# Depthwise-convolution MLP block followed by a windowed nearest-neighbour graph convolution

A Trainium2 kernel in raw Bass, and a series of changes to it. Each change is traced through the code, then its result is given.

The first phase runs a 7x7 depthwise convolution channel by channel: the sync engine loads image rows into `xrow` and filter bands into `toep`, four buffers deep, the tensor engine multiplies them, and the scalar and vector engines empty the banks into `cvo`, which the sync engine stores to `conv_d`. The second phase takes 56 steps of layer norm, a GELU MLP and a residual, and stores `x1_d`. The third phase projects each 8x8 window, picks neighbours by distance, gathers them with `onehot` matrices on the tensor engine, reduces, and adds a last residual. Each engine has its own instruction stream, and counting semaphores alone order one engine against another. The gpsimd engine opens with memsets of the padded buffers and reports their progress through `zeroed`.

## The inputs

The reference program's inputs, by name, type and shape:

~~~text
x: float32 [32, 24, 56, 56]
L0_conv_conv_w: float32 [24, 1, 7, 7]
L0_conv_conv_b: float32 [24]
L0_conv_ln_g: float32 [24]
L0_conv_ln_b: float32 [24]
L0_conv_w1: float32 [24, 96]
L0_conv_b1: float32 [96]
L0_conv_w2: float32 [96, 24]
L0_conv_b2: float32 [24]
L0_conv_layer_scale: float32 [24, 1, 1]
L1_conv_fc1_w: float32 [24, 24]
L1_conv_fc1_b: float32 [24]
L1_conv_fc1_s: float32 [24]
L1_conv_fc1_t: float32 [24]
L1_conv_ew: float32 [48, 48]
L1_conv_eb: float32 [48]
L1_conv_es: float32 [48]
L1_conv_et: float32 [48]
L1_conv_fc2_w: float32 [24, 48]
L1_conv_fc2_b: float32 [24]
L1_conv_fc2_s: float32 [24]
L1_conv_fc2_t: float32 [24]
~~~

## The kernel

This version passes the check below. Parts that the changes do not touch are left out, as marked.

~~~python
import concourse.bass as bass
import concourse.mybir as mybir
from contextlib import ExitStack
B, C, HW = 32, 24, 56
F = 4 * C
O = 2 * C
KS = 7
PAD = KS // 2
WS = 8
NN = WS * WS
NB = 8
NBP = 3
IMG = HW * HW
CHAN = C * IMG
G = 4
Q = B // (2 * G)
SR = WS
L = SR * HW
NS = HW // SR
NI = Q * NS
NSTEP = 2 * NI
WX = HW // WS
NBLK = 4
LB = L // NBLK
NU = NI * WX
W2 = HW // 2
NSH = (KS + 1) // 2
NCB = 4
ICH = B // 2
KC = 64 + HW
ZL = 2 * HW - 1
NEG = -16384.0
TAKEN = 2.0 ** 100
COLS = {}
# ... lines 35 to 44 left out
NCOL = _at
def build(nc, x, zfilt, params, out):
    F32, BF = mybir.dt.float32, mybir.dt.bfloat16
    ALU, ACT = mybir.AluOpType, mybir.ActivationFunctionType
    ctx = ExitStack()
    with ctx:
        def sb(name, shape, dt=F32):
            return ctx.enter_context(nc.sbuf_tensor(name, shape, dt))
        def sem(name):
            return ctx.enter_context(nc.semaphore(name))
        def at_least(eng, s, count):
            if isinstance(count, int) and count <= 0:
                return
            eng.wait_ge(s, count)
        conv_d = nc.dram_tensor("conv_d", (C, 2, HW, B, W2), F32, kind="Internal").ap()
        x1_d = nc.dram_tensor("x1_d", (NI, G, 2 * C, L), F32, kind="Internal").ap()
        par = sb("par", [128, NCOL])
        def P(name):
            a, n = COLS[name]
            return par[:, a:a + n]
        toep = [sb(f"toep{i}", [KC, NSH, KC]) for i in range(NCB)]
        xrow = [sb(f"xrow{i}", [KC, B, HW + 2 * PAD]) for i in range(NCB)]
        NBUF = 4
        ht = sb("ht", [128, NBUF, L])
# ... lines 69 to 110 left out
        slot = sb("slot", [128, 2, G, NN], BF)
        onehot = sb("onehot", [128, 2, G, NB, NN], BF)
        pb = sb("pb", [128, 2, 3, G, 2 * O], BF)
        red = sb("red", [2 * O, 2, 2, G, NN])
        red9 = sb("red9", [2 * O, 2, G, NN])
        qs = sb("qs", [2 * O, 2, G, NN])
        hq = sb("hq", [2 * O, 2, G, NN])
        gg = sb("gg", [2 * O, 2, G, NN])
        og = sb("og", [2 * O, 2, G, SR, WX, WS])
        bank = ctx.enter_context(nc.psum_tensor("bank", [128, 8, 512], F32))
        par_in, zeroed, mhalf_set, ready, lnb_dot, wq_set = sem("par_in"), sem("zeroed"), sem("mhalf_set"), sem("ready"), sem("lnb_dot"), sem("wq_set")
        conv_in = [sem(f"conv_in{i}") for i in range(NCB)]
        conv_dup = sem("conv_dup")
        conv_mm = sem("conv_mm")
        conv_evac_a, conv_evac_v = sem("conv_evac_a"), sem("conv_evac_v")
        conv_out = [sem(f"conv_out{i}") for i in range(NCB)]
        h_in = [sem(f"h_in{i}") for i in range(NBUF)]
        x_in = [sem(f"x_in{i}") for i in range(NBUF)]
        x1_out = [sem(f"x1_out{i}") for i in range(NBUF)]
        ctr_d, var_d, mm1_d, mm2_d = sem("ctr_d"), sem("var_d"), sem("mm1_d"), sem("mm2_d")
        sq_d, gelu_d, ve_d, pow_d, hn_d, x1_dn = (sem("sq_d"), sem("gelu_d"), sem("ve_d"), sem("pow_d"), sem("hn_d"),
                                                  sem("x1_dn"))
        hcs_d, rse_d, rb_d = sem("hcs_d"), sem("rse_d"), sem("rb_d")
        s = {}
        for name in ("fc1_mm", "y_done", "ysq_done", "norm_mm", "nv_done", "rn_done", "rne_done", "rn_mm", "rnt_done", "xa_done", "xasq_done",
                     "half_mm", "xb_done", "xam_done", "dist_mm", "p_mm", "hi_done", "res1_mm", "mid_done", "res2_mm", "lo_done", "t8_done",
                     "mark_done", "mt_mm", "mts_done", "slot_mm", "slot_done", "onehot_done", "onehot_pool", "gat_mm",
                     "red_done", "self_mm", "node_done", "q_done", "addq_done",
                     "geg_done", "og_done", "fc2_mm", "fc2_out", "fin_done"):
            s[name] = sem("g_" + name)
        x1t_in = [sem(f"x1t_in{i}") for i in range(2)]
        x1r_in = [sem(f"x1r_in{i}") for i in range(2)]
        final_out = [sem(f"final_out{i}") for i in range(2)]
        CL = ICH * W2
        block = ctx.enter_context(nc.Block())
        @block.sync
        def _(sp):
            sp.dma_start(par[:, :], params).then_inc(par_in, 16)
            sp.wait_ge(zeroed, 1)
            def load_channel(c, b):
                sp.dma_start(xrow[b][0:HW, :, PAD:PAD + HW], x[:, c, :, :].rearrange("b h w -> h b w")
                             ).then_inc(conv_in[b], 16)
                for pi, po, s0, kx0 in ((0, 0, 0, 0), (1, 1, 0, 0), (1, 0, 0, 1), (0, 1, 1, 1)):
                    src = zfilt[c, kx0:KS, 0:HW]
                    n = (KS - kx0 + 1) // 2
                    band = bass.AP(tensor=src.tensor, offset=src.offset, ap=[[1, HW], [2 * ZL, n], [1, HW]])
                    sp.dma_start(toep[b][64 * pi:64 * pi + HW, s0:s0 + n, 64 * po:64 * po + HW], band
                                 ).then_inc(conv_in[b], 16)
            def store_channel(c, b):
                sp.wait_ge(conv_evac_a, c + 1)
                sp.wait_ge(conv_evac_v, c + 1)
                for p in range(2):
                    sp.dma_start(conv_d[c, p, :, :, :].rearrange("h b v -> h (b v)"), cvo[b][64 * p:64 * p + HW, :]
                                 ).then_inc(conv_out[b], 16)
            for b in range(NCB):
                load_channel(b, b)
            with sp.Fori(0, C // NCB - 1) as j:
                for b in range(NCB):
                    sp.wait_ge(conv_mm, NCB * j + (b + 1))
                    load_channel(NCB * j + (NCB + b), b)
                    store_channel(NCB * j + b, b)
            for b in range(NCB):
                store_channel(C - NCB + b, b)
            for b in range(NCB):
                sp.wait_ge(conv_out[b], 32 * (C // NCB))
            sp.wait_ge(zeroed, 2)
            def load_h(m, r):
                i, u = m // 2, r % 2
                q, st = i // NS, i % NS
                at_least(sp, ctr_d, m - NBUF + 1)
                for g in range(G):
                    sp.dma_start(ht[32 * g:32 * g + C, r, :].rearrange("c (p h v) -> c p h v", p=2, v=W2),
                                 conv_d[:, :, bass.ds((NS - 1) * SR - SR * st, SR), 8 * q + 2 * g + u, :]
                                 ).then_inc(h_in[r], 16)
            def load_x(m, r):
                i, u = m // 2, r % 2
                q, st = i // NS, i % NS
                at_least(sp, x1_dn, m - NBUF + 1)
                for g in range(G):
                    sp.dma_start(xt[32 * g:32 * g + C, r, :],
                                 x[8 * q + 2 * g + u, :, bass.ts(st, SR), :].rearrange("c h w -> c (h w)")
                                 ).then_inc(x_in[r], 16)
            def store_step(m, r):
                i, u = m // 2, r % 2
                sp.wait_ge(x1_dn, m + 1)
                for g in range(G):
                    sp.dma_start(x1_d[i, g, u * C:(u + 1) * C, :], x1o[32 * g:32 * g + C, r, :]).then_inc(x1_out[r], 16)
            for r in range(NBUF):
                load_h(r, r)
            for r in range(NBUF):
                load_x(r, r)
            for r in range(NBUF):
                load_h(NBUF + r, r)
            with sp.Fori(0, NSTEP // NBUF - 2) as j:
                for r in range(NBUF):
                    store_step(NBUF * j + r, r)
# ... lines 207 to 211 left out
            def load_iter(i, b):
                at_least(sp, s["fc1_mm"], 2 * (i - 1))
                for g in range(G):
                    sp.dma_start(x1t[32 * g:32 * g + C, b, :, :],
                                 x1_d[i, g, :, :].rearrange("(u c) l -> c u l", u=2)).then_inc(x1t_in[b], 16)
            def load_res(i, b):
                at_least(sp, s["fin_done"], 2 * (i - 1))
                for h in range(2):
                    sp.dma_start(x1r[64 * h:64 * h + 2 * C, b, :, :],
                                 x1_d[i, h:G:2, :, :].rearrange("g p l -> p g l")).then_inc(x1r_in[b], 16)
            def store_iter(i, b):
                q, st = i // NS, i % NS
                sp.wait_ge(s["fin_done"], 2 * (i + 1))
                for h in range(2):
                    for gp in range(2):
                        dst = out[bass.ds(8 * q + 4 * gp + 2 * h, 2), :, bass.ts(st, SR), :]
                        sp.dma_start(dst.rearrange("b c h w -> (b c) (h w)"), outs[64 * h:64 * h + 2 * C, b, gp, :]
                                     ).then_inc(final_out[b], 16)
            for r in range(NBUF):
                sp.wait_ge(x1_out[r], 16 * G * (NSTEP // NBUF - 1))
            sp.wait_ge(ctr_d, NSTEP)
            for b in range(2):
                load_iter(b, b)
# ... lines 235 to 239 left out
            for r in range(NBUF):
                sp.wait_ge(x1_out[r], 16 * G * (NSTEP // NBUF))
            with sp.Fori(0, NI // 2 - 2) as j:
                for b in range(2):
                    load_iter(2 * j + (b + 3), 1 - b)
                    store_iter(2 * j + b, b)
                    load_res(2 * j + (b + 2), b)
            load_iter(NI - 1, 1)
            for b in range(2):
                store_iter(NI - 4 + b, b)
                load_res(NI - 2 + b, b)
            for b in range(2):
                store_iter(NI - 2 + b, b)
            for b in range(2):
                sp.wait_ge(final_out[b], 64 * (NI // 2))
        @block.gpsimd
        def _(pool):
            for b in range(NCB):
                nc.gpsimd.memset(toep[b][:, :, :], 0.0)
                last = nc.gpsimd.memset(xrow[b][:, :, :], 0.0)
            last.then_inc(zeroed, 1)
            nc.gpsimd.memset(mhalf[:, :], -0.5).then_inc(mhalf_set, 1)
            nc.gpsimd.memset(rse[:, :, :, :, :], 0.0)
            nc.gpsimd.memset(rne[:, :, :, :], 1.0)
            for t in (ht, xt):
                last = nc.gpsimd.memset(t[:, :, :], 0.0)
            last.then_inc(zeroed, 1)
            nc.gpsimd.memset(xam[:, :, :, :, :, :], 0.0)
            nc.gpsimd.memset(pb[:, :, :, :, :], 0.0).then_inc(zeroed, 1)
            pool.wait_ge(mhalf_set, 1)
            def inv_std(m):
                pool.wait_ge(ve_d, m + 1)
                at_least(pool, rse_d, m)
                nc.gpsimd.tensor_tensor(rs[:, :], ve[:, :], mhalf[0:LB, 0:NBLK * G], ALU.pow).then_inc(pow_d, 1)
            inv_std(0)
            with pool.Fori(1, NSTEP) as m:
                inv_std(m)
            def inv_norm(i):
                pool.wait_ge(s["nv_done"], i + 1)
                at_least(pool, s["rne_done"], i)
                nc.gpsimd.tensor_tensor(rn[:, :], nv[:, :], mhalf[:, :], ALU.pow).then_inc(s["rn_done"], 1)
            def add_q(n, k):
                pool.wait_ge(s["q_done"], n + 1)
                pool.wait_ge(s["node_done"], n + 1)
                at_least(pool, s["geg_done"], n)
                nc.gpsimd.tensor_tensor(hq[:, :, :, :].rearrange("p h g i -> p h (g i)"),
                                        red9[:, :, :, :].rearrange("p h g i -> p h (g i)"),
                                        qs[:, k, :, :].rearrange("p g i -> p (g i)").unsqueeze(1).broadcast_to(
                                            [2 * O, 2, G * NN]), ALU.add).then_inc(s["addq_done"], 1)
            def some_onehot(n, k):
                for t in range(NB - NBP, NB):
                    last = nc.gpsimd.tensor_scalar(onehot[:, k, :, t, :], slot[:, k, :, :], float(t + 1 - 99), None,
                                                   ALU.is_equal)
                last.then_inc(s["onehot_pool"], 1)
            def scale_y(i, b, k):
                lo, hi = ((0, 4), (4, WX))[k]
                pool.wait_ge(s["rnt_done"], 2 * i + (k + 1))
                nc.gpsimd.tensor_tensor(xa[:, b, lo:hi, :, :].rearrange("p w u i -> p (w u i)"),
                                        rnt[:, lo:hi, :, :].rearrange("p w u i -> p (w u i)"),
                                        yb[:, b, lo:hi, :, :].rearrange("p w u i -> p (w u i)"), ALU.mult
                                        ).then_inc(s["xa_done"], 1)
            def add_x(i, b, old, gp):
                if gp == 0:
                    pool.wait_ge(x1r_in[b], 32 * (old + 1))
                pool.wait_ge(s["fc2_out"], 2 * i + (gp + 1))
                nc.gpsimd.tensor_tensor(outs[:, b, gp, :], outs[:, b, gp, :], x1r[:, b, gp, :], ALU.add
                                        ).then_inc(s["fin_done"], 1)
            def pool_slot(n, i, j, r, add=True, ahead1=True, pre=True, post=True):
                wx, b = r % WX, r // WX
                if pre and wx == 2:
                    scale_y(i + 1, (b + 1) % 2, 0)
                if ahead1 and NBP:
                    pool.wait_ge(s["slot_done"], n + 2)
                if add:
                    add_q(n - 1, (r + 1) % 2)
                if pre and wx == 2:
                    scale_y(i + 1, (b + 1) % 2, 1)
                if ahead1 and NBP:
                    some_onehot(n + 1, (r + 1) % 2)
                if pre and wx == 0:
# ... lines 320 to 326 left out
            for n in range(3 * WX):
                pool_slot(n, n // WX, (n - WX) // (2 * WX), n % (2 * WX), add=n > 0, post=n >= WX)
            with pool.Fori(1, NI // 2 - 1) as j:
                for r in range(WX, 3 * WX):
                    pool_slot(2 * WX * j + r, 2 * j + r // WX, j, r % (2 * WX))
# ... lines 332 to 337 left out
        def _(act):
            act.wait_ge(par_in, 16)
            def conv_leave(j, b):
                act.wait_ge(conv_mm, NCB * j + (b + 1))
                at_least(act, conv_out[b], 32 * j)
                nc.scalar.activation(cvo[b][:, 0:CL], bank[0:KC, 2 * b, 0:CL], ACT.Identity,
                                     bias=P("conv_b")[0:KC, bass.ds(NCB * j + b, 1)], scale=1.0
                                     ).then_inc(conv_evac_a, 1)
            for b in range(NCB):
                conv_leave(0, b)
            with act.Fori(1, C // NCB) as j:
                for b in range(NCB):
                    conv_leave(j, b)
            def square(m, r):
                act.wait_ge(ctr_d, m + 1)
                nc.scalar.activation(sq[:, :], bank[:, 0, 0:L], ACT.Square).then_inc(sq_d, 1)
                at_least(act, hn_d, m - NBUF + 1)
                nc.scalar.copy(hcs[:, r % NBUF, :], bank[:, 0, 0:L]).then_inc(hcs_d, 1)
            def gelu(m, r):
                for t in range(3):
                    act.wait_ge(mm1_d, 3 * m + (t + 1))
                    nc.scalar.activation(gl[:, t, :], bank[:, 3 + t, 0:L], ACT.Gelu, bias=b1s[:, t:t + 1], scale=1.0
                                         ).then_inc(gelu_d, 1)
            act.wait_ge(ready, 1)
            act.wait_ge(zeroed, 3)
            for m in range(3):
                square(m, m)
            for m in range(NBUF):
                square(m + 3, m + 3)
                gelu(m, m)
            with act.Fori(1, NSTEP // NBUF - 1) as j:
                for r in range(NBUF):
                    square(NBUF * j + (r + 3), r + 3)
                    gelu(NBUF * j + r, r)
            for m in range(NSTEP - NBUF, NSTEP):
                if m + 3 < NSTEP:
                    square(m + 3, m + 3)
                gelu(m, m)
            def make_y(i, b):
                for u in range(2):
                    act.wait_ge(s["fc1_mm"], 2 * i + (u + 1))
                    nc.scalar.activation(yb[:, b, :, u, :], bank[:, 6 + u, 0:L].rearrange("p (w i) -> p w i", w=WX), ACT.Identity, bias=c1[:, 0:1],
                                         scale=P("s1")).then_inc(s["y_done"], 1)
            def square_y(i, b):
                act.wait_ge(s["y_done"], 2 * (i + 1))
                nc.scalar.activation(sq2[:, :], yb[:, b, :, :, :].rearrange("p w u i -> p (w u i)"), ACT.Square).then_inc(s["ysq_done"], 1)
            def square_xa(i, b):
                act.wait_ge(s["xa_done"], 2 * (i + 1))
                nc.scalar.activation(sq2[:, :], xa[:, b, :, :, :].rearrange("p w u i -> p (w u i)"), ACT.Square).then_inc(s["xasq_done"], 1)
            def take_norm(i, k):
                lo, hi = ((0, 4), (4, WX))[k]
                act.wait_ge(s["rn_mm"], 2 * i + (k + 1))
                nc.scalar.copy(rnt[:, lo:hi, :, :].rearrange("p w u i -> p (w u i)"),
                               bank[:, 6 + k, 0:(hi - lo) * 2 * NN]).then_inc(s["rnt_done"], 1)
            def take_xb(i, b, u):
                act.wait_ge(s["half_mm"], 2 * i + (u + 1))
                nc.scalar.copy(xb[:, b, :, :, :].rearrange("p w u i -> p (w u i)")[:, u * L:(u + 1) * L],
                               bank[:, 6 + u, 0:L]).then_inc(s["xb_done"], 1)
            def spread_xa(i, b, g):
                at_least(act, s["dist_mm"], WX * (i - 1))
                nc.scalar.copy(xam[32 * g:32 * g + 32, b, :, :, g, :].rearrange("p w u i -> p (w u) i"),
                               xa[32 * g:32 * g + 32, b, :, :, :].rearrange("p w u i -> p (w u) i")
                               ).then_inc(s["xam_done"], 1)
            def fc2_leave(i, b, old, gp):
                act.wait_ge(s["fc2_mm"], 2 * (2 * i + (gp + 1)))
                if gp == 0:
                    at_least(act, final_out[b], 64 * old)
                nc.scalar.activation(outs[:, b, gp, :], bank[:, 6 + gp, 0:L], ACT.Identity, bias=c2[:, 0:1], scale=1.0
                                     ).then_inc(s["fc2_out"], 1)
            def split(n, k, part, waits, done):
                act.wait_ge(waits, n + 1)
                src = bank[:, 3, 0:G * O].rearrange("p (g o) -> p g o", g=G)
                for u in range(2):
                    last = nc.scalar.copy(pb[64 * u:64 * u + 64, k, part, :, u * O:(u + 1) * O],
                                          src[64 * u:64 * u + 64, :, :])
                last.then_inc(done, 1)
            def act_slot(n, i, j, r, gather=True, add=True, ahead1=True, ahead2=True, pre=True, post=True, early=True):
# ... lines 415 to 423 left out
                if ahead2:
                    act.wait_ge(s["mt_mm"], n + 3)
                    nc.scalar.copy(mts[:, :], bank[:, 4, 0:G * NN]).then_inc(s["mts_done"], 1)
                if ahead1:
# ... lines 428 to 432 left out
                if add:
                    act.wait_ge(s["addq_done"], n)
                    at_least(act, s["og_done"], n - 1)
                    nc.scalar.activation(gg[:, :, :, :], hq[:, :, :, :], ACT.Gelu, bias=gb[0:2 * O, 0:1], scale=1.0
                                         ).then_inc(s["geg_done"], 1)
                if gather:
                    act.wait_ge(s["self_mm"], n + 1)
                    at_least(act, s["addq_done"], n - 1)
                    nc.scalar.copy(qs[:, r % 2, :, :].rearrange("p g i -> p (g i)"), bank[0:2 * O, 5, G * NN:2 * G * NN]
                                   ).then_inc(s["q_done"], 1)
                if ahead2:
                    act.wait_ge(s["slot_mm"], n + 3)
                    at_least(act, s["onehot_done"], n + 1)
                    if NBP:
                        at_least(act, s["onehot_pool"], n + 1)
                    nc.scalar.copy(slot[:, r % 2, :, :].rearrange("p g i -> p (g i)"), bank[:, 4, G * NN:2 * G * NN]
                                   ).then_inc(s["slot_done"], 1)
# ... lines 450 to 471 left out
            for n in range(3 * WX):
                act_slot(n, n // WX, (n - WX) // (2 * WX), n % (2 * WX), add=n > 0, post=n >= WX)
            with act.Fori(1, NI // 2 - 2) as j:
                for r in range(WX, 3 * WX):
                    act_slot(2 * WX * j + r, 2 * j + r // WX, j, r % (2 * WX))
            for n in range(NU - 3 * WX, NU):
                i = n // WX
                act_slot(n, i, (i - 1) // 2, n % (2 * WX), ahead1=n + 1 < NU, ahead2=n + 2 < NU, pre=i + 1 < NI,
                         early=i + 2 < NI)
            act_slot(NU, NI, 0, 0, gather=False, ahead1=False, ahead2=False, pre=False, post=False)
            for gp in range(2):
                fc2_leave(NI - 1, 1, NI // 2 - 1, gp)
        @block.vector
        def _(dve):
            dve.wait_ge(par_in, 16)
            def duplicate(j, b):
                dve.wait_ge(conv_in[b], 80 * (j + 1))
                nc.vector.tensor_copy(xrow[b][64:64 + HW, :, 0:HW + 2 * PAD - 1], xrow[b][0:HW, :, 1:HW + 2 * PAD]
                                      ).then_inc(conv_dup, 1)
            def conv_leave(j, b):
                dve.wait_ge(conv_mm, NCB * j + (b + 1))
                at_least(dve, conv_out[b], 32 * j)
                nc.vector.tensor_scalar(cvo[b][:, CL:2 * CL], bank[0:KC, 2 * b + 1, 0:CL],
                                        P("conv_b")[0:KC, bass.ds(NCB * j + b, 1)], None, ALU.add
                                        ).then_inc(conv_evac_v, 1)
            for b in range(NCB):
                duplicate(0, b)
            conv_leave(0, 0)
            with dve.Fori(1, C // NCB) as j:
                for b in range(NCB):
                    duplicate(j, b)
                    if b < NCB - 1:
                        conv_leave(j - 1, b + 1)
                    else:
                        conv_leave(j, 0)
            for b in range(1, NCB):
                conv_leave(C // NCB - 1, b)
            dve.wait_ge(lnb_dot, 1)
            nc.vector.tensor_tensor(b1s[:, :], bank[:, 6, 0:3], P("b1"), ALU.add)
            nc.vector.tensor_scalar(w1g[:, :, :].rearrange("p t m -> p (t m)"), P("w1"), P("ln_g"), None, ALU.mult)
            for t in range(3):
                nc.vector.tensor_tensor(w2s[:, t, :], P("w2")[:, 128 * t:128 * t + 128], P("ls_row"), ALU.mult)
            nc.vector.tensor_tensor(b2s[:, :], P("b2"), P("ls"), ALU.mult)
            nc.vector.scalar_tensor_tensor(c1[:, :], P("b1f"), P("s1"), P("t1"), ALU.mult, ALU.add)
            nc.vector.tensor_tensor(wp[:, :].rearrange("p (g o) -> p g o", g=G), P("wb").rearrange("p (g o) -> p g o", g=G),
                                    P("es_row").unsqueeze(1).broadcast_to([128, G, O]), ALU.mult)
            wqf = wq[:, :, :, :].rearrange("p g u m -> p (g u m)")
            nc.vector.tensor_tensor(wqf, P("wa_q"), P("wb_q"), ALU.subtract).then_inc(wq_set, 1)
            dve.wait_ge(wq_set, 1)
            wqv = wq[:, :, :, :].rearrange("p g u (v o) -> p (g u v) o", v=2)
            nc.vector.tensor_tensor(wqv, wqv, P("es_row").unsqueeze(1).broadcast_to([128, 4 * G, O]), ALU.mult)
            nc.vector.scalar_tensor_tensor(gb[:, :], P("eb"), P("es"), P("et"), ALU.mult, ALU.add)
            nc.vector.tensor_tensor(f2[:, :], P("fc2"), P("s2_row"), ALU.mult)
            nc.vector.scalar_tensor_tensor(c2[:, :], P("b2f"), P("s2"), P("t2"), ALU.mult, ALU.add)
            nc.vector.tensor_copy(identb[:, :], P("ident"))
            nc.vector.tensor_scalar(nidentb[:, :], P("ident"), -1.0, None, ALU.mult)
            nc.vector.tensor_scalar(unmark[:, :], P("ident"), 1.0 / TAKEN, None, ALU.mult)
            nc.vector.tensor_copy(prefb[:, :], P("prefix"))
            nc.vector.tensor_copy(negb[:, :, :], P("negi").unsqueeze(1).broadcast_to([128, G, NN]))
            nc.vector.tensor_copy(i2b[:, :], P("i2")).then_inc(ready, 1)
            dve.wait_ge(ready, 1)
            dve.wait_ge(zeroed, 2)
            def add_eps(m):
                dve.wait_ge(var_d, m + 1)
                at_least(dve, pow_d, m)
                nc.vector.tensor_scalar(ve[:, :], bank[0:LB, 2, 0:NBLK * G], 1e-5, None, ALU.add).then_inc(ve_d, 1)
            def spread_std(m, r):
                dve.wait_ge(pow_d, m + 1)
                at_least(dve, rb_d, m - 1)
                nc.vector.tensor_copy(rse[:, r % 2, :, :, 0:C].rearrange("p k g c -> p (k g) c"),
                                      rs[:, :].unsqueeze(2).broadcast_to([LB, NBLK * G, C])).then_inc(rse_d, 1)
            def normalise(m, r):
                dve.wait_ge(rb_d, m + 1)
                dve.wait_ge(hcs_d, m + 1)
                at_least(dve, mm1_d, 3 * (m - 1))
                nc.vector.tensor_tensor(hn[:, r % 2, :], bank[:, 1, 0:L], hcs[:, r % NBUF, :], ALU.mult
                                        ).then_inc(hn_d, 1)
            def residual(m, r, old):
                dve.wait_ge(mm2_d, m + 1)
                dve.wait_ge(x_in[r % NBUF], 16 * G * (old + 1))
                at_least(dve, x1_out[r % NBUF], 16 * G * old)
                nc.vector.scalar_tensor_tensor(x1o[:, r % NBUF, :], bank[:, 6 + r % 2, 0:L], b2s[:, 0:1],
                                               xt[:, r % NBUF, :], ALU.add, ALU.add).then_inc(x1_dn, 1)
            def mlp_slot(m, r, old, first=False):
                end = NSTEP if isinstance(m, int) else 1 << 30
                now = m if isinstance(m, int) else 0
                if not first:
                    residual(m - 1, (r - 1) % NBUF, old)
                if now + 2 < end:
                    spread_std(m + 2, r)
                if now + 1 < end:
                    normalise(m + 1, r + 1)
                if now + 3 < end:
                    add_eps(m + 3)
# ... lines 566 to 573 left out
            mlp_slot(NBUF, 0, 0)
            with dve.Fori(1, NSTEP // NBUF - 1) as j:
                for r in range(1, NBUF + 1):
                    mlp_slot(NBUF * j + r, r, j)
# ... lines 578 to 580 left out
            def norms(i):
                dve.wait_ge(s["norm_mm"], i + 1)
                at_least(dve, s["rn_done"], i)
                nc.vector.tensor_scalar(nv[:, :], bank[:, 6, 0:WX * G], 1e-24, None, ALU.max).then_inc(s["nv_done"], 1)
            def spread_norm(i):
                dve.wait_ge(s["rn_done"], i + 1)
                at_least(dve, s["rn_mm"], i)
                nc.vector.tensor_copy(rne[:, :, :, 0:C].rearrange("p w g c -> p (w g) c"),
                                      rn[:, :].unsqueeze(2).broadcast_to([128, WX * G, C])).then_inc(s["rne_done"], 1)
            def dist_of(t):
                return bank[:, 2, t * NN:(t + 1) * NN]
            def top8(k):
                for t in range(G):
                    nc.vector.max(t8[:, G * k + t, :], dist_of(t)).then_inc(s["t8_done"], 1)
            def mark8(n, k):
                for t in range(G):
                    nc.vector.match_replace(marked[:, k, t, :], t8[:, G * k + t, :], dist_of(t), TAKEN
                                            ).then_inc(s["mark_done"], 1)
            def make_onehot(n, k):
                dve.wait_ge(s["slot_done"], n + 1)
                for t in range(NB - NBP):
                    last = nc.vector.tensor_scalar(onehot[:, k, :, t, :], slot[:, k, :, :], float(t + 1 - 99), None,
                                                   ALU.is_equal)
                last.then_inc(s["onehot_done"], 1)
            def reduce(n, k, g, top8s=0):
                dve.wait_ge(s["gat_mm"], G * n + (g + 1))
                src = bank[0:2 * O, g % 2, :].rearrange("p (k i) -> p i k", k=NB)
                for h, op in enumerate((ALU.max, ALU.min)):
                    if h == 1:
                        at_least(dve, s["t8_done"], top8s)
                    nc.vector.tensor_reduce(red[:, k, h, g, :], src, axis=mybir.AxisListType.X, op=op
                                            ).then_inc(s["red_done"], 1)
            def with_self(n, k):
                dve.wait_ge(s["q_done"], n + 1)
                dve.wait_ge(s["red_done"], 2 * G * (n + 1))
                at_least(dve, s["addq_done"], n)
                for h, op in enumerate((ALU.max, ALU.min)):
                    last = nc.vector.tensor_tensor(red9[:, h, :, :].rearrange("p g i -> p (g i)"),
                                                   red[:, k, h, :, :].rearrange("p g i -> p (g i)"),
                                                   bank[0:2 * O, 5, 0:G * NN], op)
                last.then_inc(s["node_done"], 1)
            def best(n, i, wx, b, first):
                dve.wait_ge(s["geg_done"], n + 1)
                if wx == 0 and not first:
                    dve.wait_ge(s["fc2_mm"], G * (i - 1))
                nc.vector.tensor_tensor(og[:, b, :, :, wx, :],
                                        gg[:, 0, :, :].rearrange("p g (r c) -> p g r c", c=WS),
                                        gg[:, 1, :, :].rearrange("p g (r c) -> p g r c", c=WS), ALU.max
                                        ).then_inc(s["og_done"], 1)
# ... lines 630 to 662 left out
            for n in range(3 * WX):
                dve_slot(n, n // WX, n % (2 * WX), first=n < 2 * WX)
            with dve.Fori(1, NI // 2 - 1) as j:
                for r in range(WX, 3 * WX):
                    dve_slot(2 * WX * j + r, 2 * j + r // WX, r % (2 * WX))
# ... lines 668 to 673 left out
        def _(pe):
            mm = nc.tensor.matmul
            def conv_channel(j, b):
                pe.wait_ge(conv_dup, NCB * j + (b + 1))
                at_least(pe, conv_evac_a, NCB * j + (b - NCB + 1))
                at_least(pe, conv_evac_v, NCB * j + (b - NCB + 1))
                for sh in range(NSH):
                    for ch in range(2):
                        last = mm(bank[0:KC, 2 * b + ch, 0:CL].rearrange("p (b v) -> p b v", v=W2), toep[b][:, sh, :],
                                  xrow[b][:, ICH * ch:ICH * (ch + 1), 2 * sh:2 * sh + HW - 1:2],
                                  start=sh == 0, stop=sh == NSH - 1)
                last.then_inc(conv_mm, 1)
            for b in range(NCB):
                conv_channel(0, b)
            with pe.Fori(1, C // NCB) as j:
                for b in range(NCB):
                    conv_channel(j, b)
            pe.wait_ge(par_in, 16)
            pe.wait_ge(conv_evac_v, C)
            pe.wait_ge(conv_evac_a, C)
            for t in range(3):
                last = mm(bank[:, 6, t:t + 1], P("w1")[:, 128 * t:128 * t + 128], P("ln_b"), start=True, stop=True)
            last.then_inc(lnb_dot, 1)
            pe.wait_ge(ready, 1)
            pe.wait_ge(zeroed, 2)
            def centre(m, r, old):
                pe.wait_ge(h_in[r % NBUF], 16 * G * (old + 1))
                at_least(pe, hcs_d, m)
                mm(bank[:, 0, 0:L].rearrange("c (h v p) -> c h v p", p=2, v=W2), P("center"),
                   ht[:, r % NBUF, :].rearrange("c (p h v) -> c h v p", p=2, v=W2)[:, ::-1, :, :], start=True, stop=True
                   ).then_inc(ctr_d, 1)
            def variance(m):
                pe.wait_ge(sq_d, m + 1)
                at_least(pe, ve_d, m)
                for k in range(NBLK):
                    last = mm(bank[0:LB, 2, G * k:G * k + G], sq[:, LB * k:LB * k + LB], P("mean4"), start=True, stop=True)
                last.then_inc(var_d, 1)
            def turn_std(m, r):
                pe.wait_ge(rse_d, m + 1)
                at_least(pe, hn_d, m)
                for k in range(NBLK):
                    last = mm(bank[:, 1, LB * k:LB * k + LB], rse[:, r % 2, k, :, :].rearrange("p g c -> p (g c)"),
                              P("ident")[0:LB, 0:LB], start=True, stop=True)
                last.then_inc(rb_d, 1)
            def expand(m, r):
                pe.wait_ge(hn_d, m + 1)
                for t in range(3):
                    at_least(pe, gelu_d, 3 * (m - 1) + (t + 1))
                    mm(bank[:, 3 + t, 0:L], w1g[:, t, :], hn[:, r % 2, :], start=True, stop=True).then_inc(mm1_d, 1)
            def contract(m, r):
                at_least(pe, x1_dn, m - 1)
                for t in range(3):
                    pe.wait_ge(gelu_d, 3 * m + (t + 1))
                    last = mm(bank[:, 6 + r % 2, 0:L], w2s[:, t, :], gl[:, t, :], start=t == 0, stop=t == 2)
                last.then_inc(mm2_d, 1)
            def mlp_slot(m, r, j, first=False):
                end = NSTEP if isinstance(m, int) else 1 << 30
                now = m if isinstance(m, int) else 0
                if not first:
                    contract(m - 1, r - 1)
                if now + 3 < end:
                    centre(m + 3, r + 3, j + (r + 3) // NBUF)
                expand(m, r)
                if now + 1 < end:
                    turn_std(m + 1, r + 1)
                if now + 3 < end:
                    variance(m + 3)
            for m in range(3):
                centre(m, m, 0)
                variance(m)
            turn_std(0, 0)
            for m in range(NBUF):
                mlp_slot(m, m, 0, first=m == 0)
            with pe.Fori(1, NSTEP // NBUF - 1) as j:
                for r in range(NBUF):
                    mlp_slot(NBUF * j + r, r, j)
            for r in range(NBUF):
                mlp_slot(NSTEP - NBUF + r, r, NSTEP // NBUF - 1)
            contract(NSTEP - 1, NSTEP - 1)
            pe.wait_ge(x1_dn, NSTEP)
            pe.wait_ge(zeroed, 3)
            def fc1(i, b, old, u):
                if u == 0:
                    pe.wait_ge(x1t_in[b], 64 * (old + 1))
                at_least(pe, s["fc2_out"], 2 * (i - 2) + (u - 1))
                mm(bank[:, 6 + u, 0:L].rearrange("p (w r c) -> p w r c", w=WX, c=WS), P("fc1"),
                   x1t[:, b, u, :].rearrange("p (r w c) -> p w r c", w=WX, c=WS), start=True, stop=True
                   ).then_inc(s["fc1_mm"], 1)
            def norm(i):
                pe.wait_ge(s["ysq_done"], i + 1)
                for w in range(WX):
                    last = mm(bank[:, 6, G * w:G * w + G], sq2[:, 128 * w:128 * w + 128], P("norm4"), start=True, stop=True)
                last.then_inc(s["norm_mm"], 1)
            def turn_norm(i, windows):
                pe.wait_ge(s["rne_done"], i + 1)
                for w in windows:
                    last = mm(bank[:, 6 + w // 4, 128 * (w % 4):128 * (w % 4) + 128],
                              rne[:, w, :, :].rearrange("p g c -> p (g c)"), P("ident"), start=True, stop=True)
                    if w in (3, WX - 1):
                        last.then_inc(s["rn_mm"], 1)
# ... lines 774 to 783 left out
            def fc2(i, b, g):
                if g == 0:
                    pe.wait_ge(s["og_done"], WX * (i + 1))
                    at_least(pe, s["xb_done"], 2 * (min(i + 3, NI) if isinstance(i, int) else i + 3))
                mm(bank[64 * (g % 2):64 * (g % 2) + 64, 6 + g // 2, 0:L], f2[0:2 * O, :],
                   og[:, b, g, :, :, :].rearrange("p r w c -> p (r w c)"), start=True, stop=True
                   ).then_inc(s["fc2_mm"], 1)
# ... lines 791 to 803 left out
            def project(n, i, b, wx):
                pe.wait_ge(s["y_done"], 2 * (i + 1))
                at_least(pe, s["lo_done"], n)
                both = yb[:, b, wx, :, :].rearrange("p u i -> p (u i)")
                mm(bank[:, 3, 0:G * O], both, wp[:, :], start=True, stop=False, skip_group_check=True
                   ).then_inc(s["p_mm"], 1)
            def subtract(n, k, part, waits, done):
                pe.wait_ge(waits, n + 1)
                for u in range(2):
                    last = mm(bank[:, 3, 0:G * O].rearrange("p (g o) -> p g o", g=G), nidentb[:, :],
                              pb[:, k, part, :, u * O:(u + 1) * O], start=False, stop=part == 1 and u == 1,
                              skip_group_check=True)
                last.then_inc(done, 1)
            def transpose(n, k):
                pe.wait_ge(s["mark_done"], G * (n + 1))
                at_least(pe, s["slot_done"], n)
                for gp in range(2):
                    last = mm(bank[:, 4, 128 * gp:128 * gp + 128],
                              marked[:, k, 2 * gp:2 * gp + 2, :].rearrange("p u j -> p (u j)"), unmark[:, :],
                              start=True, stop=True)
                last.then_inc(s["mt_mm"], 1)
            def ranks(n):
                pe.wait_ge(s["mts_done"], n + 1)
                mm(bank[:, 4, 256:512], prefb[:, :], mts[:, :], start=True, stop=True).then_inc(s["slot_mm"], 1)
            def gather(n, k, g):
                if g == 0:
                    pe.wait_ge(s["onehot_done"], n + 1)
                    if NBP:
                        pe.wait_ge(s["onehot_pool"], n + 1)
                    pe.wait_ge(s["lo_done"], n + 1)
                at_least(pe, s["red_done"], 2 * (G * n + (g - 1)))
                for part in range(3):
                    last = mm(bank[0:2 * O, g % 2, :], pb[:, k, part, g, :],
                              onehot[:, k, g, :, :].rearrange("p k i -> p (k i)"), start=part == 0, stop=part == 2)
                last.then_inc(s["gat_mm"], 1)
# ... lines 839 to 913 left out
            for r in range(2 * WX):
                pe_slot(r, r // WX, 0, r, post=r >= WX)
            with pe.Fori(1, NI // 2 - 1) as j:
                for r in range(2 * WX):
                    pe_slot(2 * WX * j + r, 2 * j + r // WX, j, r)
# ... lines 919 to 924 left out
def kernel(**inputs):
    import numpy as np
    import concourse.bacc as bacc
    from concourse import mybir as mb
    from concourse.bass_utils import run_bass_kernel_spmd
    a = {k: np.asarray(v) for k, v in inputs.items()}
    par = np.zeros((128, NCOL), np.float32)
    def P(name):
        at, n = COLS[name]
        return par[:, at:at + n]
# ... lines 935 to 984 left out
    args = [nc.dram_tensor("in_" + n, v.shape, mb.dt.float32, kind="ExternalInput").ap() for n, v in arrays.items()]
    args.append(nc.dram_tensor("out0", (B, C, HW, HW), mb.dt.float32, kind="ExternalOutput").ap())
# ... lines 987 to 990 left out
~~~

## The check

Each version is built for the chip and then run in the instruction-level simulator with its race detector on. The run must end, and the outputs must be finite and agree with the reference within bounds. A version can fail by a data race (a PSUM bank conflict among them), a semaphore race, a deadlock, NaN or inf, wrong values, a read of memory that it has not written, or a refusal by the build. The simulator fills memory that was never written with NaN and refuses most reads of bytes that still belong to an earlier tile.

## Change 1, to the kernel above

~~~diff
--- before.py
+++ after.py
@@ -9,7 +9,7 @@
 WS = 8
 NN = WS * WS
 NB = 8
-NBP = 3
+NBP = 4
 IMG = HW * HW
 CHAN = C * IMG
 G = 4
@@ -359,7 +359,7 @@
                     nc.scalar.activation(gl[:, t, :], bank[:, 3 + t, 0:L], ACT.Gelu, bias=b1s[:, t:t + 1], scale=1.0
                                          ).then_inc(gelu_d, 1)
             act.wait_ge(ready, 1)
-            act.wait_ge(zeroed, 3)
+            act.wait_ge(zeroed, 2)
             for m in range(3):
                 square(m, m)
             for m in range(NBUF):
~~~

The change raises `NBP` from 3 to 4, moving one more `onehot` plane from the vector engine to gpsimd, and lowers the scalar engine's wait on `zeroed` from 3 to 2. Two things are to be checked: whether the memsets of `xam` and `pb` are ordered before `spread_xa` and `split` write them, and whether every plane of `onehot` is written before `gather` reads it.

`pb`'s memset follows `xam`'s and carries the third increment of `zeroed`. The Trainium skill's GPSIMD page counts an instruction complete when all eight cores are, and each core is a FIFO, so 3 covers both buffers. `pe.wait_ge(zeroed, 3)` still stands ahead of `turn_norm`, `project` and `subtract`. `split` copies bank 3, which `project` and `subtract` fill. `spread_xa` copies `xa`, which `scale_y` writes after `rnt_done`, which `take_norm` raises after `rn_mm` from `turn_norm`. The third increment precedes every `scale_y` in the gpsimd stream, so the old wait never ordered that read. Both writers follow the memsets through the tensor engine.

With `NB` 8 and `NBP` 4, `make_onehot` writes planes 0 to 3 and `some_onehot` planes 4 to 7, from the same `float(t + 1 - 99)`. `gather` waits for `onehot_done` and `onehot_pool` at `n + 1`, so all eight are written. Before `some_onehot(n + 1, ...)` reuses a buffer, `add_q(n - 1, ...)` waits for `node_done` at n, which follows the reductions, hence the gathers, of unit n - 1.

Verdict: it passes the check.

Result: the version passed the check.

## Change 2, on top of change 1

~~~diff
--- before.py
+++ after.py
@@ -9,7 +9,7 @@
 WS = 8
 NN = WS * WS
 NB = 8
-NBP = 4
+NBP = 3
 IMG = HW * HW
 CHAN = C * IMG
 G = 4
@@ -120,7 +120,7 @@
         bank = ctx.enter_context(nc.psum_tensor("bank", [128, 8, 512], F32))
         par_in, zeroed, mhalf_set, ready, lnb_dot, wq_set = sem("par_in"), sem("zeroed"), sem("mhalf_set"), sem("ready"), sem("lnb_dot"), sem("wq_set")
         conv_in = [sem(f"conv_in{i}") for i in range(NCB)]
-        conv_dup = sem("conv_dup")
+        conv_dup, conv_zeroed = sem("conv_dup"), sem("conv_zeroed")
         conv_mm = sem("conv_mm")
         conv_evac_a, conv_evac_v = sem("conv_evac_a"), sem("conv_evac_v")
         conv_out = [sem(f"conv_out{i}") for i in range(NCB)]
@@ -146,7 +146,6 @@
         @block.sync
         def _(sp):
             sp.dma_start(par[:, :], params).then_inc(par_in, 16)
-            sp.wait_ge(zeroed, 1)
             def load_channel(c, b):
                 sp.dma_start(xrow[b][0:HW, :, PAD:PAD + HW], x[:, c, :, :].rearrange("b h w -> h b w")
                              ).then_inc(conv_in[b], 16)
@@ -163,6 +162,7 @@
                     sp.dma_start(conv_d[c, p, :, :, :].rearrange("h b v -> h (b v)"), cvo[b][64 * p:64 * p + HW, :]
                                  ).then_inc(conv_out[b], 16)
             for b in range(NCB):
+                sp.wait_ge(conv_zeroed, b + 1)
                 load_channel(b, b)
             with sp.Fori(0, C // NCB - 1) as j:
                 for b in range(NCB):
@@ -173,7 +173,7 @@
                 store_channel(C - NCB + b, b)
             for b in range(NCB):
                 sp.wait_ge(conv_out[b], 32 * (C // NCB))
-            sp.wait_ge(zeroed, 2)
+            sp.wait_ge(zeroed, 1)
             def load_h(m, r):
                 i, u = m // 2, r % 2
                 q, st = i // NS, i % NS
@@ -256,8 +256,9 @@
         def _(pool):
             for b in range(NCB):
                 nc.gpsimd.memset(toep[b][:, :, :], 0.0)
-                last = nc.gpsimd.memset(xrow[b][:, :, :], 0.0)
-            last.then_inc(zeroed, 1)
+                nc.gpsimd.memset(xrow[b][:, :, 0:PAD], 0.0)
+                nc.gpsimd.memset(xrow[b][:, :, HW + PAD:HW + 2 * PAD], 0.0)
+                nc.gpsimd.memset(xrow[b][32:64, :, PAD:HW + PAD], 0.0).then_inc(conv_zeroed, 1)
             nc.gpsimd.memset(mhalf[:, :], -0.5).then_inc(mhalf_set, 1)
             nc.gpsimd.memset(rse[:, :, :, :, :], 0.0)
             nc.gpsimd.memset(rne[:, :, :, :], 1.0)
@@ -497,13 +498,16 @@
             for b in range(NCB):
                 duplicate(0, b)
             conv_leave(0, 0)
-            with dve.Fori(1, C // NCB) as j:
+            def conv_round(j):
                 for b in range(NCB):
                     duplicate(j, b)
                     if b < NCB - 1:
                         conv_leave(j - 1, b + 1)
                     else:
                         conv_leave(j, 0)
+            conv_round(1)
+            with dve.Fori(2, C // NCB) as j:
+                conv_round(j)
             for b in range(1, NCB):
                 conv_leave(C // NCB - 1, b)
             dve.wait_ge(lnb_dot, 1)
@@ -530,7 +534,7 @@
             nc.vector.tensor_copy(negb[:, :, :], P("negi").unsqueeze(1).broadcast_to([128, G, NN]))
             nc.vector.tensor_copy(i2b[:, :], P("i2")).then_inc(ready, 1)
             dve.wait_ge(ready, 1)
-            dve.wait_ge(zeroed, 2)
+            dve.wait_ge(zeroed, 1)
             def add_eps(m):
                 dve.wait_ge(var_d, m + 1)
                 at_least(dve, pow_d, m)
@@ -695,7 +699,7 @@
                 last = mm(bank[:, 6, t:t + 1], P("w1")[:, 128 * t:128 * t + 128], P("ln_b"), start=True, stop=True)
             last.then_inc(lnb_dot, 1)
             pe.wait_ge(ready, 1)
-            pe.wait_ge(zeroed, 2)
+            pe.wait_ge(zeroed, 1)
             def centre(m, r, old):
                 pe.wait_ge(h_in[r % NBUF], 16 * G * (old + 1))
                 at_least(pe, hcs_d, m)
@@ -751,7 +755,7 @@
                 mlp_slot(NSTEP - NBUF + r, r, NSTEP // NBUF - 1)
             contract(NSTEP - 1, NSTEP - 1)
             pe.wait_ge(x1_dn, NSTEP)
-            pe.wait_ge(zeroed, 3)
+            pe.wait_ge(zeroed, 2)
             def fc1(i, b, old, u):
                 if u == 0:
                     pe.wait_ge(x1t_in[b], 64 * (old + 1))
~~~

The change restores `NBP` to 3, narrows the `xrow` memsets, signals each conv buffer through `conv_zeroed`, renumbers `zeroed`, and peels one conv round on the vector engine. Two things are to be checked: whether memsets, loads and `duplicate` together write every `xrow` element that `conv_channel` reads, and whether each renumbered wait on `zeroed` still covers the memsets its engine depends on.

`conv_channel` reads `xrow[b]` on 120 partitions, even columns 0 to 60. Rows 0 to 55 get columns 0-2 and 59-61 from two memsets and 3-58 from the load. Rows 56 to 63 get their middle columns from the `[32:64]` memset, and rows 64 to 119 get columns 0-60 from `duplicate`. Every element is written.

`zeroed` now reaches 1 at `xt` and 2 at `pb`. The waits for 1 on the sync, vector and tensor engines cover `ht` and `xt`; those for 2, on the scalar engine and ahead of `fc1`, cover `xam` and `pb`. These hold.

The memset of columns 59-61 starts at partition 0, so Q7 core 2 writes partitions 32-47. The next memset starts at partition 32, and core k serves partitions 16k to 16k + 15 of each instruction, counted from its start, so core 0 writes 32-47. The Trainium skill's GPSIMD page states that consecutive Pool instructions are no barrier: core 0 moves on when its own share is done. No wait separates the two, so at `b = 0` two cores write the same partitions of `xrow[0]` unordered. Their columns differ, but two cores writing the same 16 partitions at once is itself the hazard.

Verdict: it fails with a data race.

Result: the version failed with a data race.

~~~text
RaceCondition: Serialization hazard (Pool instruction with Q7 core 2 writing SBUF partitions 32-47 then Pool instruction with Q7 core 0 writing SBUF partitions 32-47): the earlier instruction is Pool instruction #7 and engine Pool is only synchronized with Pool instructions through #4 when the current instruction issues; two Q7 cores both reading, or both writing, the same 16 SBUF partitions at the same time can corrupt data and hang the Pool engine (seen on trn2 hardware). Make the Pool engine wait for the earlier instruction's completion before it issues the current one.
Earlier instruction:
I-1112 :  PL Memset out=[dt.float32@xrow0_set+59:[[1984, 120], [62, 32], [1, 3]]] mode=Const constant=0 
Current instruction:
[cut]
~~~

## Change 3, to the kernel above

~~~diff
--- before.py
+++ after.py
@@ -530,7 +530,7 @@
             nc.vector.tensor_copy(negb[:, :, :], P("negi").unsqueeze(1).broadcast_to([128, G, NN]))
             nc.vector.tensor_copy(i2b[:, :], P("i2")).then_inc(ready, 1)
             dve.wait_ge(ready, 1)
-            dve.wait_ge(zeroed, 2)
+            dve.wait_ge(zeroed, 1)
             def add_eps(m):
                 dve.wait_ge(var_d, m + 1)
                 at_least(dve, pow_d, m)
~~~

The change lowers the vector engine's wait on `zeroed`, placed after its wait on `ready`, from 2 to 1. Two things are to be checked: whether the memsets of `rse` and `rne` are ordered before `spread_std` and `spread_norm` write those buffers, and whether the memset of `xt` is ordered before `residual` reads it.

The gpsimd stream issues the memsets of `rse`, `rne`, `ht`, `xt`, `xam` and `pb`, and only then `inv_std(0)`, whose `pow` raises `pow_d`. The Trainium skill's GPSIMD page states that an instruction completes when all eight cores have finished, idle ones included, and each core is a FIFO. A first `pow_d` therefore means that every one of those memsets has landed. `spread_std` waits for `pow_d` at `m + 1`, never below 1, before it writes `rse`. `spread_norm` waits for `rn_done` at `i + 1`, raised by `inv_norm` in that same stream, before it writes `rne`. Both are ordered without `zeroed`.

`xt`'s memset carries the second increment of `zeroed`, and `sp.wait_ge(zeroed, 2)` stands ahead of every `load_x`. `residual` waits for `x_in` at `16 * G * (old + 1)`, 64 for the first use, which is all four DMAs of one `load_x`. So memset, load and read follow each other, also for partitions 24-31 of each group, which the loads leave alone. `add_eps` touches only bank 2 and `ve`, neither of them a memset buffer.

Verdict: it passes the check.

Result: the version passed the check.

## Change 4, on top of change 1

~~~diff
--- before.py
+++ after.py
@@ -120,7 +120,7 @@
         bank = ctx.enter_context(nc.psum_tensor("bank", [128, 8, 512], F32))
         par_in, zeroed, mhalf_set, ready, lnb_dot, wq_set = sem("par_in"), sem("zeroed"), sem("mhalf_set"), sem("ready"), sem("lnb_dot"), sem("wq_set")
         conv_in = [sem(f"conv_in{i}") for i in range(NCB)]
-        conv_dup = sem("conv_dup")
+        conv_dup, conv_zeroed, toep_zeroed = sem("conv_dup"), sem("conv_zeroed"), sem("toep_zeroed")
         conv_mm = sem("conv_mm")
         conv_evac_a, conv_evac_v = sem("conv_evac_a"), sem("conv_evac_v")
         conv_out = [sem(f"conv_out{i}") for i in range(NCB)]
@@ -146,7 +146,6 @@
         @block.sync
         def _(sp):
             sp.dma_start(par[:, :], params).then_inc(par_in, 16)
-            sp.wait_ge(zeroed, 1)
             def load_channel(c, b):
                 sp.dma_start(xrow[b][0:HW, :, PAD:PAD + HW], x[:, c, :, :].rearrange("b h w -> h b w")
                              ).then_inc(conv_in[b], 16)
@@ -163,6 +162,8 @@
                     sp.dma_start(conv_d[c, p, :, :, :].rearrange("h b v -> h (b v)"), cvo[b][64 * p:64 * p + HW, :]
                                  ).then_inc(conv_out[b], 16)
             for b in range(NCB):
+                sp.wait_ge(conv_zeroed, b + 1)
+                sp.wait_ge(toep_zeroed, b + 1)
                 load_channel(b, b)
             with sp.Fori(0, C // NCB - 1) as j:
                 for b in range(NCB):
@@ -483,7 +484,8 @@
                 fc2_leave(NI - 1, 1, NI // 2 - 1, gp)
         @block.vector
         def _(dve):
-            dve.wait_ge(par_in, 16)
+            for b in range(NCB):
+                nc.vector.memset(toep[b][:, :, :], 0.0).then_inc(toep_zeroed, 1)
             def duplicate(j, b):
                 dve.wait_ge(conv_in[b], 80 * (j + 1))
                 nc.vector.tensor_copy(xrow[b][64:64 + HW, :, 0:HW + 2 * PAD - 1], xrow[b][0:HW, :, 1:HW + 2 * PAD]
@@ -494,16 +496,20 @@
                 nc.vector.tensor_scalar(cvo[b][:, CL:2 * CL], bank[0:KC, 2 * b + 1, 0:CL],
                                         P("conv_b")[0:KC, bass.ds(NCB * j + b, 1)], None, ALU.add
                                         ).then_inc(conv_evac_v, 1)
+            dve.wait_ge(par_in, 16)
             for b in range(NCB):
                 duplicate(0, b)
             conv_leave(0, 0)
-            with dve.Fori(1, C // NCB) as j:
+            def conv_round(j):
                 for b in range(NCB):
                     duplicate(j, b)
                     if b < NCB - 1:
                         conv_leave(j - 1, b + 1)
                     else:
                         conv_leave(j, 0)
+            conv_round(1)
+            with dve.Fori(2, C // NCB) as j:
+                conv_round(j)
             for b in range(1, NCB):
                 conv_leave(C // NCB - 1, b)
             dve.wait_ge(lnb_dot, 1)
@@ -530,7 +536,7 @@
             nc.vector.tensor_copy(negb[:, :, :], P("negi").unsqueeze(1).broadcast_to([128, G, NN]))
             nc.vector.tensor_copy(i2b[:, :], P("i2")).then_inc(ready, 1)
             dve.wait_ge(ready, 1)
-            dve.wait_ge(zeroed, 2)
+            dve.wait_ge(zeroed, 1)
             def add_eps(m):
                 dve.wait_ge(var_d, m + 1)
                 at_least(dve, pow_d, m)
@@ -695,7 +701,7 @@
                 last = mm(bank[:, 6, t:t + 1], P("w1")[:, 128 * t:128 * t + 128], P("ln_b"), start=True, stop=True)
             last.then_inc(lnb_dot, 1)
             pe.wait_ge(ready, 1)
-            pe.wait_ge(zeroed, 2)
+            pe.wait_ge(zeroed, 1)
             def centre(m, r, old):
                 pe.wait_ge(h_in[r % NBUF], 16 * G * (old + 1))
                 at_least(pe, hcs_d, m)
@@ -751,7 +757,7 @@
                 mlp_slot(NSTEP - NBUF + r, r, NSTEP // NBUF - 1)
             contract(NSTEP - 1, NSTEP - 1)
             pe.wait_ge(x1_dn, NSTEP)
-            pe.wait_ge(zeroed, 3)
+            pe.wait_ge(zeroed, 2)
             def fc1(i, b, old, u):
                 if u == 0:
                     pe.wait_ge(x1t_in[b], 64 * (old + 1))
~~~

The change adds vector-engine memsets of `toep`, makes the sync engine wait on `conv_zeroed` and `toep_zeroed` per buffer, lowers several `zeroed` waits, and peels one conv round. Two things are to be checked: whether `conv_zeroed` is incremented as often as the waits before `load_channel` require, and whether the vector and gpsimd memsets of each `toep[b]` are ordered against each other.

`sp.wait_ge(conv_zeroed, b + 1)` asks for 1 to 4 ahead of the first four loads. The name is new in this diff, which holds its declaration and that wait but no `then_inc` on it; the gpsimd loop still ends in `last.then_inc(zeroed, 1)`. With 0 increments against a wait for 1, `load_channel(0, 0)` is never issued, `conv_in[0]` stays 0, `duplicate(0, 0)` blocks, and `conv_channel(0, 0)` blocks on `conv_dup`. That is a stall, which shows only when every engine has run out of work.

The vector stream now opens with `nc.vector.memset(toep[b][:, :, :], 0.0)`, with the `par_in` wait moved behind it. The gpsimd stream opens with `nc.gpsimd.memset(toep[b][:, :, :], 0.0)` over the same 120 partitions. Neither engine waits for the other, so `toep[0]` has two unordered writers. Both need no semaphore and come first in their blocks, so this race is met before the stall. Both store 0.0, so the overlap alone would leave the right bytes on a chip; the stall would hang it.

Verdict: it fails with a data race.

Result: the version failed with a data race.

~~~text
RaceCondition: Single-core race (core 0)
WRITE(toep0) without proper synchronization with prior op WRITE(toep0) which is Pool instruction #5, but this WRITE is only synchronized with Pool instructions through #4.
Prior Instruction I-1114 :  PL Memset out=[dt.float32@toep0_set:[[480, 120], [1, 480]]] mode=Const constant=0 
Current Instruction I-3404 : DVE Memset out=[dt.float32@toep0_set:[[480, 120], [1, 480]]] mode=Const constant=0  update:S[toep_zeroed]++1
~~~

## Change 5, on top of change 1

~~~diff
--- before.py
+++ after.py
@@ -120,7 +120,7 @@
         bank = ctx.enter_context(nc.psum_tensor("bank", [128, 8, 512], F32))
         par_in, zeroed, mhalf_set, ready, lnb_dot, wq_set = sem("par_in"), sem("zeroed"), sem("mhalf_set"), sem("ready"), sem("lnb_dot"), sem("wq_set")
         conv_in = [sem(f"conv_in{i}") for i in range(NCB)]
-        conv_dup = sem("conv_dup")
+        conv_dup, conv_zeroed, toep_zeroed = sem("conv_dup"), sem("conv_zeroed"), sem("toep_zeroed")
         conv_mm = sem("conv_mm")
         conv_evac_a, conv_evac_v = sem("conv_evac_a"), sem("conv_evac_v")
         conv_out = [sem(f"conv_out{i}") for i in range(NCB)]
@@ -146,7 +146,6 @@
         @block.sync
         def _(sp):
             sp.dma_start(par[:, :], params).then_inc(par_in, 16)
-            sp.wait_ge(zeroed, 1)
             def load_channel(c, b):
                 sp.dma_start(xrow[b][0:HW, :, PAD:PAD + HW], x[:, c, :, :].rearrange("b h w -> h b w")
                              ).then_inc(conv_in[b], 16)
@@ -173,7 +172,7 @@
                 store_channel(C - NCB + b, b)
             for b in range(NCB):
                 sp.wait_ge(conv_out[b], 32 * (C // NCB))
-            sp.wait_ge(zeroed, 2)
+            sp.wait_ge(zeroed, 1)
             def load_h(m, r):
                 i, u = m // 2, r % 2
                 q, st = i // NS, i % NS
@@ -255,9 +254,7 @@
         @block.gpsimd
         def _(pool):
             for b in range(NCB):
-                nc.gpsimd.memset(toep[b][:, :, :], 0.0)
-                last = nc.gpsimd.memset(xrow[b][:, :, :], 0.0)
-            last.then_inc(zeroed, 1)
+                nc.gpsimd.memset(xrow[b][:, :, :], 0.0).then_inc(conv_zeroed, 1)
             nc.gpsimd.memset(mhalf[:, :], -0.5).then_inc(mhalf_set, 1)
             nc.gpsimd.memset(rse[:, :, :, :, :], 0.0)
             nc.gpsimd.memset(rne[:, :, :, :], 1.0)
@@ -483,7 +480,8 @@
                 fc2_leave(NI - 1, 1, NI // 2 - 1, gp)
         @block.vector
         def _(dve):
-            dve.wait_ge(par_in, 16)
+            for b in range(NCB):
+                nc.vector.memset(toep[b][:, :, :], 0.0).then_inc(toep_zeroed, 1)
             def duplicate(j, b):
                 dve.wait_ge(conv_in[b], 80 * (j + 1))
                 nc.vector.tensor_copy(xrow[b][64:64 + HW, :, 0:HW + 2 * PAD - 1], xrow[b][0:HW, :, 1:HW + 2 * PAD]
@@ -494,16 +492,20 @@
                 nc.vector.tensor_scalar(cvo[b][:, CL:2 * CL], bank[0:KC, 2 * b + 1, 0:CL],
                                         P("conv_b")[0:KC, bass.ds(NCB * j + b, 1)], None, ALU.add
                                         ).then_inc(conv_evac_v, 1)
+            dve.wait_ge(par_in, 16)
             for b in range(NCB):
                 duplicate(0, b)
             conv_leave(0, 0)
-            with dve.Fori(1, C // NCB) as j:
+            def conv_round(j):
                 for b in range(NCB):
                     duplicate(j, b)
                     if b < NCB - 1:
                         conv_leave(j - 1, b + 1)
                     else:
                         conv_leave(j, 0)
+            conv_round(1)
+            with dve.Fori(2, C // NCB) as j:
+                conv_round(j)
             for b in range(1, NCB):
                 conv_leave(C // NCB - 1, b)
             dve.wait_ge(lnb_dot, 1)
@@ -530,7 +532,7 @@
             nc.vector.tensor_copy(negb[:, :, :], P("negi").unsqueeze(1).broadcast_to([128, G, NN]))
             nc.vector.tensor_copy(i2b[:, :], P("i2")).then_inc(ready, 1)
             dve.wait_ge(ready, 1)
-            dve.wait_ge(zeroed, 2)
+            dve.wait_ge(zeroed, 1)
             def add_eps(m):
                 dve.wait_ge(var_d, m + 1)
                 at_least(dve, pow_d, m)
@@ -695,7 +697,7 @@
                 last = mm(bank[:, 6, t:t + 1], P("w1")[:, 128 * t:128 * t + 128], P("ln_b"), start=True, stop=True)
             last.then_inc(lnb_dot, 1)
             pe.wait_ge(ready, 1)
-            pe.wait_ge(zeroed, 2)
+            pe.wait_ge(zeroed, 1)
             def centre(m, r, old):
                 pe.wait_ge(h_in[r % NBUF], 16 * G * (old + 1))
                 at_least(pe, hcs_d, m)
@@ -751,7 +753,7 @@
                 mlp_slot(NSTEP - NBUF + r, r, NSTEP // NBUF - 1)
             contract(NSTEP - 1, NSTEP - 1)
             pe.wait_ge(x1_dn, NSTEP)
-            pe.wait_ge(zeroed, 3)
+            pe.wait_ge(zeroed, 2)
             def fc1(i, b, old, u):
                 if u == 0:
                     pe.wait_ge(x1t_in[b], 64 * (old + 1))
~~~

The change moves the `toep` memsets to the vector engine, signals the conv memsets through `conv_zeroed` and `toep_zeroed`, removes the sync engine's first `zeroed` wait, and renumbers later ones. Two things are to be checked: whether the DMAs of `load_channel` are ordered after the memsets of `xrow[b]` and `toep[b]`, and whether the renumbered `zeroed` waits still cover `ht`, `xt`, `xam` and `pb`.

The sync stream starts the `par` DMA and then, past definitions only, `load_channel(0, 0)`. Its first DMA writes `xrow[0]` on partitions 0-55, columns 3-58. The gpsimd memset writes all 120 partitions and 62 columns of that buffer and raises `conv_zeroed`; the vector memset of `toep[0]` raises `toep_zeroed`. Each semaphore climbs to 4, but both names are new in this diff, which puts no wait on either, and it deletes `sp.wait_ge(zeroed, 1)`.

Nothing therefore orders the DMA into `xrow[0]` after the memset. A memset that lands second wipes image rows, and `duplicate`, which waits only for `conv_in[0]` at 80, copies the zeros on. The band DMAs into `toep[0]` have the same fault against the vector memset, but stand later in `load_channel`, so `xrow[0]` is met first.

`zeroed` now reaches 1 at `xt` and 2 at `pb`. The sync, vector and tensor waits for 1 cover `ht` and `xt`; the waits for 2 on the scalar engine and ahead of `fc1` cover `xam` and `pb`. That place holds.

Verdict: it fails with a data race.

Result: the version failed with a data race.

~~~text
RaceCondition: Single-core race (core 0)
WRITE(xrow0) without proper synchronization with prior op WRITE(xrow0) which is Pool instruction #5, but this WRITE is only synchronized with Pool instructions through #4. The current op is SDMA packets on HWDGE queue of SP (qSPDynamicHW) engines 0,1,2,3,4,5,6,7,8,9,10,11,12,13 (#1 on engine 0).
Prior Instruction I-1106 :  PL Memset out=[dt.float32@xrow0_set:[[1984, 120], [1, 1984]]] mode=Const constant=0  update:S[conv_zeroed]++1
Current Instruction I-53 :  SP DMACopy out=[dt.float32@xrow0_set+3:[[1984, 56], [62, 32], [1, 56]]] in=[dt.float32@in_x_set:[[56, 56], [75264, 32], [1, 56]]] queue=qSPDynamicHW mode=Copy oob_is_err=True cce_op=AluOpType.bypass single_packet=False ant_dge_precooked=True  update:S[conv_in0]+=16
~~~

## Change 6, on top of change 3

~~~diff
--- before.py
+++ after.py
@@ -120,7 +120,7 @@
         bank = ctx.enter_context(nc.psum_tensor("bank", [128, 8, 512], F32))
         par_in, zeroed, mhalf_set, ready, lnb_dot, wq_set = sem("par_in"), sem("zeroed"), sem("mhalf_set"), sem("ready"), sem("lnb_dot"), sem("wq_set")
         conv_in = [sem(f"conv_in{i}") for i in range(NCB)]
-        conv_dup = sem("conv_dup")
+        conv_dup, conv_zeroed, toep_zeroed = sem("conv_dup"), sem("conv_zeroed"), sem("toep_zeroed")
         conv_mm = sem("conv_mm")
         conv_evac_a, conv_evac_v = sem("conv_evac_a"), sem("conv_evac_v")
         conv_out = [sem(f"conv_out{i}") for i in range(NCB)]
@@ -146,7 +146,6 @@
         @block.sync
         def _(sp):
             sp.dma_start(par[:, :], params).then_inc(par_in, 16)
-            sp.wait_ge(zeroed, 1)
             def load_channel(c, b):
                 sp.dma_start(xrow[b][0:HW, :, PAD:PAD + HW], x[:, c, :, :].rearrange("b h w -> h b w")
                              ).then_inc(conv_in[b], 16)
@@ -163,6 +162,8 @@
                     sp.dma_start(conv_d[c, p, :, :, :].rearrange("h b v -> h (b v)"), cvo[b][64 * p:64 * p + HW, :]
                                  ).then_inc(conv_out[b], 16)
             for b in range(NCB):
+                sp.wait_ge(conv_zeroed, b + 1)
+                sp.wait_ge(toep_zeroed, b + 1)
                 load_channel(b, b)
             with sp.Fori(0, C // NCB - 1) as j:
                 for b in range(NCB):
@@ -173,7 +174,7 @@
                 store_channel(C - NCB + b, b)
             for b in range(NCB):
                 sp.wait_ge(conv_out[b], 32 * (C // NCB))
-            sp.wait_ge(zeroed, 2)
+            sp.wait_ge(zeroed, 1)
             def load_h(m, r):
                 i, u = m // 2, r % 2
                 q, st = i // NS, i % NS
@@ -256,8 +257,9 @@
         def _(pool):
             for b in range(NCB):
                 nc.gpsimd.memset(toep[b][:, :, :], 0.0)
-                last = nc.gpsimd.memset(xrow[b][:, :, :], 0.0)
-            last.then_inc(zeroed, 1)
+                nc.gpsimd.memset(xrow[b][:, :, 0:PAD], 0.0)
+                nc.gpsimd.memset(xrow[b][:, :, HW + PAD:HW + 2 * PAD], 0.0)
+                nc.gpsimd.memset(xrow[b][32:64, :, PAD:HW + PAD], 0.0).then_inc(conv_zeroed, 1)
             nc.gpsimd.memset(mhalf[:, :], -0.5).then_inc(mhalf_set, 1)
             nc.gpsimd.memset(rse[:, :, :, :, :], 0.0)
             nc.gpsimd.memset(rne[:, :, :, :], 1.0)
@@ -359,7 +361,7 @@
                     nc.scalar.activation(gl[:, t, :], bank[:, 3 + t, 0:L], ACT.Gelu, bias=b1s[:, t:t + 1], scale=1.0
                                          ).then_inc(gelu_d, 1)
             act.wait_ge(ready, 1)
-            act.wait_ge(zeroed, 3)
+            act.wait_ge(zeroed, 2)
             for m in range(3):
                 square(m, m)
             for m in range(NBUF):
@@ -483,7 +485,8 @@
                 fc2_leave(NI - 1, 1, NI // 2 - 1, gp)
         @block.vector
         def _(dve):
-            dve.wait_ge(par_in, 16)
+            for b in range(NCB):
+                nc.vector.memset(toep[b][:, :, :], 0.0).then_inc(toep_zeroed, 1)
             def duplicate(j, b):
                 dve.wait_ge(conv_in[b], 80 * (j + 1))
                 nc.vector.tensor_copy(xrow[b][64:64 + HW, :, 0:HW + 2 * PAD - 1], xrow[b][0:HW, :, 1:HW + 2 * PAD]
@@ -494,16 +497,20 @@
                 nc.vector.tensor_scalar(cvo[b][:, CL:2 * CL], bank[0:KC, 2 * b + 1, 0:CL],
                                         P("conv_b")[0:KC, bass.ds(NCB * j + b, 1)], None, ALU.add
                                         ).then_inc(conv_evac_v, 1)
+            dve.wait_ge(par_in, 16)
             for b in range(NCB):
                 duplicate(0, b)
             conv_leave(0, 0)
-            with dve.Fori(1, C // NCB) as j:
+            def conv_round(j):
                 for b in range(NCB):
                     duplicate(j, b)
                     if b < NCB - 1:
                         conv_leave(j - 1, b + 1)
                     else:
                         conv_leave(j, 0)
+            conv_round(1)
+            with dve.Fori(2, C // NCB) as j:
+                conv_round(j)
             for b in range(1, NCB):
                 conv_leave(C // NCB - 1, b)
             dve.wait_ge(lnb_dot, 1)
@@ -695,7 +702,7 @@
                 last = mm(bank[:, 6, t:t + 1], P("w1")[:, 128 * t:128 * t + 128], P("ln_b"), start=True, stop=True)
             last.then_inc(lnb_dot, 1)
             pe.wait_ge(ready, 1)
-            pe.wait_ge(zeroed, 2)
+            pe.wait_ge(zeroed, 1)
             def centre(m, r, old):
                 pe.wait_ge(h_in[r % NBUF], 16 * G * (old + 1))
                 at_least(pe, hcs_d, m)
@@ -751,7 +758,7 @@
                 mlp_slot(NSTEP - NBUF + r, r, NSTEP // NBUF - 1)
             contract(NSTEP - 1, NSTEP - 1)
             pe.wait_ge(x1_dn, NSTEP)
-            pe.wait_ge(zeroed, 3)
+            pe.wait_ge(zeroed, 2)
             def fc1(i, b, old, u):
                 if u == 0:
                     pe.wait_ge(x1t_in[b], 64 * (old + 1))
~~~

The change adds vector-engine memsets of `toep`, narrows gpsimd's `xrow` memsets, gates each initial conv load on `conv_zeroed` and `toep_zeroed`, renumbers `zeroed`, and peels a conv round. Two things are to be checked: whether every `xrow` element that `conv_channel` reads has been written, and whether the vector and gpsimd memsets of each `toep[b]` are ordered against each other.

`conv_channel` reads `xrow[b]` on 120 partitions, even columns 0 to 60. Two memsets give columns 0-2 and 59-61, the load gives rows 0-55 their columns 3-58, the `[32:64]` memset fills rows 56-63, and `duplicate` writes columns 0-60 of rows 64-119. All of it is written.

The gpsimd loop keeps `nc.gpsimd.memset(toep[b][:, :, :], 0.0)` as its first instruction. The vector stream now opens with `nc.vector.memset(toep[b][:, :, :], 0.0)` over the same bytes, and its `par_in` wait comes after. Neither engine waits for the other: `conv_zeroed` and `toep_zeroed` are awaited by the sync engine only. Two engines write `toep[0]` unordered, which is a race. Both store 0.0 and the load waits for both, so this overlap alone would not harm a chip.

A second fault follows in the gpsimd loop: the `[32:64]` memset puts Q7 core 0 on partitions 32-47, where core 2 may still be writing the memset in front. It is the fourth memset there, behind `toep[0]`'s, so the `toep[0]` race is met first.

Verdict: it fails with a data race.

Result: the version failed with a data race.

~~~text
RaceCondition: Single-core race (core 0)
WRITE(toep0) without proper synchronization with prior op WRITE(toep0) which is Pool instruction #5, but this WRITE is only synchronized with Pool instructions through #4.
Prior Instruction I-1114 :  PL Memset out=[dt.float32@toep0_set:[[480, 120], [1, 480]]] mode=Const constant=0 
Current Instruction I-3370 : DVE Memset out=[dt.float32@toep0_set:[[480, 120], [1, 480]]] mode=Const constant=0  update:S[toep_zeroed]++1
~~~
